# A change to a kernel

A Trainium2 kernel in raw Bass. Each change is traced through the code before it is run; then its result is given, and at the end why.

## The inputs

From the reference program:

~~~python
kernel_name = 'mk_gnn_resnorm_d2_gnn_r16_554ca6'
~~~

The reference program's inputs, by name, type and shape:

~~~text
x: float32 [6250, 256]
src: int32 [100000]
dst: int32 [100000]
edge_type_3: int32 [100000]
node_type_4: int32 [6250]
L0_gnn_W: float32 [256, 256]
L1_gnn_W_Q: float32 [3, 4, 8, 32, 32]
L1_gnn_W_K: float32 [3, 4, 8, 32, 32]
L1_gnn_W_V: float32 [3, 4, 8, 32, 32]
L1_gnn_W_E: float32 [3, 3, 8, 32, 32]
L1_gnn_mu: float32 [3, 8, 3]
L1_gnn_Wo: float32 [3, 256, 256]
L1_gnn_bo: float32 [3, 256]
L1_gnn_ln1_g: float32 [3, 256]
L1_gnn_ln1_b: float32 [3, 256]
L1_gnn_ln2_g: float32 [3, 256]
L1_gnn_ln2_b: float32 [3, 256]
L1_gnn_w1: float32 [3, 256, 1024]
L1_gnn_b1: float32 [3, 1024]
L1_gnn_w2: float32 [3, 1024, 256]
L1_gnn_b2: float32 [3, 256]
L1_gnn_out_g: float32 [256]
L1_gnn_out_b: float32 [256]
~~~

## The kernel

This version passes the check below. Parts that the changes do not touch are left out, as marked.

~~~python
import concourse.bass as bass
from concourse import mybir
from contextlib import ExitStack
F32 = mybir.dt.float32
I32 = mybir.dt.int32
BF16 = mybir.dt.bfloat16
U8 = mybir.dt.uint8
ALU = mybir.AluOpType
ACT = mybir.ActivationFunctionType
AX = mybir.AxisListType
PE_ENGINE = mybir.EngineType.PE
DVE_ENGINE = mybir.EngineType.DVE
ACT_ENGINE = mybir.EngineType.Activation
P = 128
N, E, D = 6250, 100000, 256
LAYERS, HEADS, HD = 3, 8, 32
# ... lines 17 to 23 left out
TILES = 16
DUOS = TILES // 2
# ... lines 26 to 33 left out
GROUP = 2 * P
# ... lines 35 to 39 left out
UROW = HEADS * UHEAD
# ... lines 41 to 56 left out
def need(eng, sem, value):
    if isinstance(value, int) and value <= 0:
        return
    eng.wait_ge(sem, value)
# ... lines 61 to 95 left out
def constants(nc, g):
    with ExitStack() as ctx:
# ... lines 98 to 107 left out
        with nc.Block() as block:
# ... lines 109 to 116 left out
            def _(t):
                t.wait_ge(made, 6)
                t.wait_ge(masks, 3)
                t.transpose(g.ps[:, 0, 0:WINDOWS], type_rows_f[:], g.ident[0:WINDOWS, 0:WINDOWS]).then_inc(turned, 1)
            @block.gpsimd
            def _(pool):
                nc.gpsimd.memset(g.ident[:], 0.0).then_inc(made, 1)
                nc.gpsimd.memset(g.tile_hot[:], 1.0).then_inc(made, 1)
                pool.wait_ge(made, 2)
                nc.gpsimd.affine_select(out=g.ident[:], in_=g.ident[:], compare_op=ALU.not_equal, fill=1.0,
                                        base=0, pattern=[[-1, P]], channel_multiplier=1).then_inc(made, 1)
                nc.gpsimd.affine_select(out=g.tile_hot[:], in_=g.tile_hot[:], compare_op=ALU.is_ge, fill=0.0,
                                        base=0, pattern=[[-HEADS, TILES]], channel_multiplier=1).then_inc(made, 1)
                pool.wait_ge(made, 4)
                nc.gpsimd.affine_select(out=g.tile_hot[:], in_=g.tile_hot[:], compare_op=ALU.is_ge, fill=0.0,
                                        base=HEADS - 1, pattern=[[HEADS, TILES]],
# ... lines 133 to 136 left out
            def _(v):
# ... lines 138 to 143 left out
                v.tensor_single_scalar(diff[:], diff[:], HEADS - 1, ALU.bitwise_and).then_inc(masks, 1)
                v.wait_ge(masks, 1)
                v.tensor_single_scalar(g.same_head[:], diff[:], 0, ALU.is_equal).then_inc(masks, 1)
                v.tensor_scalar(g.minus_ident[:], g.ident[:], -1.0, None, ALU.mult)
# ... lines 148 to 155 left out
def index_tiles(nc, g):
    with ExitStack() as ctx:
# ... lines 158 to 242 left out
        with nc.Block() as block:
# ... lines 244 to 288 left out
            def _(t):
# ... lines 290 to 299 left out
                for c in range(CHUNKS):
                    t.wait_ge(place_ready, c + 1)
                    tr = t.transpose(ps[:, 2 + c // 4, (c % 4) * P:(c % 4 + 1) * P], place[:, c, :], g.ident[:])
# ... lines 303 to 318 left out
                for c in range(CHUNKS):
                    tr = t.transpose(ps[:, 4 + c // 4, (c % 4) * P:(c % 4 + 1) * P], deg_cols[:, c * P:(c + 1) * P], g.ident[:])
# ... lines 321 to 328 left out
                for rows, bank in ((src_f, 6), (kv_f, 2)):
                    for c in range(CHUNKS):
                        tr = t.transpose(ps[:, bank + c // 4, (c % 4) * P:(c % 4 + 1) * P], rows[:, c, :], g.ident[:])
# ... lines 332 to 366 left out
            def _(v):
# ... lines 368 to 396 left out
                then(v.tensor_reduce(count_col[:], probed_low[:], AX.X, ALU.add))
                then(v.scalar_tensor_tensor(out=end_col[:], in0=first[:], scalar=float(P), in1=count_col[:], op0=ALU.mult, op1=ALU.add))
                v.tensor_scalar(end_diag[:], g.ident[:, 0:WINDOWS], end_col[:], None, ALU.mult).then_inc(end_ready, 1)
# ... lines 400 to 414 left out
                then(v.tensor_reduce(tv[:, PAST], mask[:], AX.X, ALU.add))
# ... lines 416 to 419 left out
                then(v.tensor_reduce(tv[:, AT], mask[:], AX.X, ALU.add))
# ... lines 421 to 426 left out
                then(v.tensor_reduce(tv[:, PAST], mask[:], AX.X, ALU.add))
# ... lines 428 to 431 left out
                for c in range(CHUNKS):
                    d = v.tensor_scalar(wdiag[:, c, :], g.ident[:], tv[:, WIN_NEXT, c:c + 1], None, ALU.mult)
# ... lines 434 to 505 left out
                def table(tab, lots, words_each, part, word, lag, row, factor, offset):
                    words = tab[part:part + 1, 0:lots * words_each].rearrange("p (b c) -> p b c", c=words_each)
                    skip, turn = divmod(lag, LOT)
# ... lines 509 to 568 left out
                table(g.tab, LOTS, WORDS, 32, LOT, 2 * LAG_SUM, own, 512, first_bank)
                table(g.tab, LOTS, WORDS, 32, 2 * LOT, 2 * LAG_SUM, following, 512, first_bank)
                table(g.tab, LOTS, WORDS, 64, 0, LAG_EVAC, previous, 512, first_bank)
                table(g.tab, LOTS, WORDS, 64, LOT, LAG_EVAC, where[:, 0], UROW, UNREAD_ROW * UROW)
# ... lines 573 to 591 left out
def gcn_edges(nc, g):
    with ExitStack() as ctx:
# ... lines 594 to 603 left out
        hot8 = sb("gc_hot8", [P, 2, DUOS, GROUP], U8)
        hot_t8 = sb("gc_hot_t8", [P, 2, DUOS, GROUP], U8)
# ... lines 606 to 623 left out
        with nc.Block() as block:
            @block.sync
            def _(sp):
                def load_keys(i):
                    for b in range(2):
                        tiles = g.key_d[bass.ds(2 * TILES * i + TILES * b, TILES), :]
                        sp.dma_start(kt[:, b, :], tiles[:, None, :].to_broadcast([TILES, HEADS, P])).then_inc(keys_in[b], 16)
                def store_hots(i, b):
                    blk = 2 * i + b
                    need_apart(sp, hot8_made, DUOS * blk + DUOS)
                    sp.dma_start(g.hot_d[bass.ds(blk, 1)].rearrange("b p c -> (b p) c"),
                                 hot8[:, b].rearrange("p u e -> p (u e)")).then_inc(hot8_stored[b], 16)
                    need_apart(sp, hot_t8_made, DUOS * blk + DUOS)
                    sp.dma_start(g.hot_t_d[bass.ds(blk, 1)].rearrange("b p c -> (b p) c"),
# ... lines 638 to 662 left out
            def _(act):
# ... lines 664 to 670 left out
                def turn(i, last=False):
                    for k in range(2 if last else RING):
# ... lines 673 to 678 left out
                        if not last:
                            b, u = divmod(k, DUOS)
# ... lines 681 to 692 left out
            def _(t):
                def clear(bank):
                    return t.matmul(bank, g.zeros_b[:, 0:P], g.zeros_b[:, 0:D], start=True, stop=True, skip_group_check=True)
                def turn(i):
                    for k in range(RING):
# ... lines 698 to 707 left out
                        for j in range(2):
                            tr = t.transpose(g.ps[:, k % TURN_BANKS, j * P:(j + 1) * P], hot[:, k, j, :], g.ident[:])
# ... lines 710 to 729 left out
            def _(v):
# ... lines 731 to 783 left out
                def copy_columns(i, k):
                    b, u = divmod(k, DUOS)
# ... lines 786 to 851 left out
def gcn_nodes(nc, g):
    with ExitStack() as ctx:
# ... lines 854 to 874 left out
        with nc.Block() as block:
# ... lines 876 to 894 left out
            def _(t):
                t.wait_ge(w_in, 16)
                def emit(n, b, i):
                    if real(n):
                        t.wait_ge(scaled, n + 1)
                        need(t, copied, n)
                        for q in range(2 * windows_of(n)):
                            tr = t.transpose(ps[:, 0, q * P:(q + 1) * P], a[:, b, q // 2, (q % 2) * P:(q % 2 + 1) * P], g.ident[:])
# ... lines 903 to 936 left out
def project(nc, g, layer):
    with ExitStack() as ctx:
# ... lines 939 to 945 left out
        wk = sb("pj_wk", [P, HEADS, HD])
        wkt = sb("pj_wkt", [HD, HEADS, P])
        we = sb("pj_we", [HD, EDGE_TYPES, HEADS, HD])
        mu = sb("pj_mu", [P, HEADS, EDGE_TYPES])
        w = sb("pj_w", [P, HEADS, PROJ, HD])
        x = sb("pj_x", [P, 2, D])
        xm = sb("pj_xm", [P, 2, HEADS, NODE_TYPES, HD])
        xmt = sb("pj_xmt", [P, 2, HEADS, P])
        ks = sb("pj_k", [P, 2, EDGE_TYPES, HEADS, HD])
        vs = sb("pj_v", [P, 2, HEADS, UHEAD])
# ... lines 956 to 971 left out
        with nc.Block() as block:
            @block.sync
            def _(sp):
# ... lines 975 to 978 left out
                sp.dma_start(mu[:].rearrange("p h t -> p (h t)"),
                             g.mu[bass.ds(layer, 1)].rearrange("a h t -> a (h t)")
                             .to_broadcast([P, HEADS * EDGE_TYPES])).then_inc(k_in, 16)
# ... lines 982 to 997 left out
            def _(t):
                t.wait_ge(k_in, 16 * (NODE_TYPES + 2))
                for h in range(HEADS):
                    tr = t.transpose(ps[0:HD, h // 4, (h % 4) * P:(h % 4 + 1) * P], wk[:, h, :], g.ident[:])
                tr.then_inc(kt_turned, 1)
                t.wait_ge(kt_copied, 1)
                for h in range(HEADS):
# ... lines 1005 to 1007 left out
                def turn(n, b):
                    t.wait_ge(masked, n + 1)
                    need(t, copied, n)
                    for h in range(HEADS):
                        tr = t.transpose(ps[:, h // 4, (h % 4) * P:(h % 4 + 1) * P],
                                         xm[:, b, h].rearrange("p t d -> p (t d)"), g.ident[:])
# ... lines 1014 to 1042 left out
                for t in range(NODE_TYPES):
                    rows = slice(t * HD, (t + 1) * HD)
                    for dram, dest in ((g.w_q, w[rows, :, 0, :]), (g.w_v, w[rows, :, 1, :])):
                        act.dma_start(dest, dram[bass.ds(layer, 1), t].rearrange("a h d e -> (a d) h e")).then_inc(w_in, 16)
                act.wait_ge(kt_turned, 1)
                act.copy(wkt[:].rearrange("p (b h) n -> p b (h n)", b=2), ps[0:HD, 0:2, :]).then_inc(kt_copied, 1)
                def copy(n, b):
                    act.wait_ge(turned, n + 1)
                    need(act, mixed, n - 1)
                    act.copy(xmt[:, b].rearrange("p (k h) n -> p k (h n)", k=2), ps[:, 0:2, :]).then_inc(copied, 1)
                def out(i, b):
                    n = 2 * i + b
                    act.wait_ge(mixed, n + 1)
                    need(act, stored[b], 32 * i)
                    for k, heads in enumerate(BANK_HEADS):
                        act.copy(vs[:, b, heads[0]:heads[-1] + 1, 0:HD], bank(b, k)[:, :, 1, :]).then_inc(out_v, 1)
                act.wait_ge(ones_set, 1)
                copy(0, 0)
                load(1, 0)
                copy(1, 1)
                load(1, 1)
                out(0, 0)
                def turn(i, more=2):
                    copy(2 * i, 0)
                    load(i + 1, 0)
                    out(i - 1, 1)
                    copy(2 * i + 1, 1)
                    if more == 2:
                        load(i + 1, 1)
                    out(i, 0)
                with act.Fori(1, TURNS - 2) as i:
                    turn(i)
                turn(TURNS - 2, more=1)
                copy(FILLED - 1, 0)
                out(TURNS - 2, 1)
                out(TURNS - 1, 0)
            @block.gpsimd
            def _(pool):
                nc.gpsimd.memset(vs[:, :, :, HD:UHEAD], 1.0).then_inc(ones_set, 1)
                def mask(i, b):
                    n = 2 * i + b
                    shape = [P, HEADS, NODE_TYPES, HD]
                    types = g.type_hot[:, bass.ds(n, 1), :][:, :, :, None].to_broadcast(shape)
                    pool.wait_ge(x_in[b], 16 * i + 16)
                    need(pool, turned, n - 1)
                    nc.gpsimd.tensor_tensor(xm[:, b],
                                    x[:, b, :].rearrange("p (h d) -> p h d", h=HEADS)[:, :, None, :].to_broadcast(shape),
                                    types, ALU.mult).then_inc(masked, 1)
                mask(0, 0)
                mask(0, 1)
                with pool.Fori(1, TURNS - 1) as i:
                    mask(i, 0)
                    mask(i, 1)
                mask(TURNS - 1, 0)
            @block.vector
            def _(v):
                v.wait_ge(k_in, 16 * (NODE_TYPES + 2))
                v.tensor_scalar(mu[:], mu[:], float(HD) ** -0.5, None, ALU.mult).then_inc(mu_scaled, 1)
                def out(i, b):
                    n = 2 * i + b
                    need(v, stored[b], 32 * i)
                    for k, heads in enumerate(BANK_HEADS):
                        q_row = g.sums[:, bass.ds(UROW * (n + 2) + heads[0] * HD, len(heads) * HD)]
                        v.wait_ge(out_v, 3 * n + k + 1)
                        v.tensor_copy(ks[:, b, :, heads[0]:heads[-1] + 1, :].rearrange("p t h e -> p h t e"),
                                      bank(b, k)[:, :, 2:PROJ, :])
                        d = v.tensor_copy(q_row.rearrange("p (h e) -> p h e", e=HD), bank(b, k)[:, :, 0, :])
                    d.then_inc(out_k, 1)
                v.wait_ge(w_mixed, 1)
                v.wait_ge(mu_scaled, 1)
                for half in range(2):
                    shape = [P, 4, EDGE_TYPES, HD]
                    d = v.tensor_tensor(w[:, 4 * half:4 * half + 4, 2:PROJ, :],
                                        ps[:, 2 + half, 0:4 * EDGE_TYPES * HD].rearrange("p (h t e) -> p h t e", h=4, t=EDGE_TYPES),
                                        mu[:, 4 * half:4 * half + 4, :, None].to_broadcast(shape), ALU.mult)
                d.then_inc(w_ready, 1)
                with v.Fori(1, TURNS) as i:
                    out(i - 1, 0)
                    out(i - 1, 1)
                out(TURNS - 1, 0)
# ... lines 1123 to 1135 stand in the diff
    def __init__(self, nc, ctx):
        def sb(name, shape):
            return ctx.enter_context(nc.sbuf_tensor(name, shape, F32))
        self.wo = sb("nw_wo", [P, 2, D])
        self.w1 = sb("nw_w1", [P, 2, HIDDEN])
        self.w2 = sb("nw_w2", [P, HC, D])
        self.b1_row = sb("nw_b1_row", [HC, P])
        self.rows = sb("nw_rows", [P, 6, D])
        self.loaded = ctx.enter_context(nc.semaphore("nw_loaded"))
def attention_edges(nc, g, layer, nw):
    with ExitStack() as ctx:
        def sb(name, shape, dt=F32):
            return ctx.enter_context(nc.sbuf_tensor(name, shape, dt))
        def sem(name):
            s = ctx.enter_context(nc.semaphore(name))
            sems.append(s)
            return s
        sems = []
        kv = sb("at_kv", [P, 2 * RING, SLOT])
        stage = sb("at_stage", [P, 2, 2 * RING], I32)
        prod = sb("at_prod", [P, 2, GROUP * 2])
        wv = sb("at_wv", [P, WRING, 2, UROW])
        hot = sb("at_hot", [P, HRING, 2, P])
        hot_t = sb("at_hot_t", [P, HRING, 2, P])
        hot8 = sb("at_hot8", [P, 2, DUOS, GROUP], U8)
        hot_t8 = sb("at_hot_t8", [P, 2, DUOS, GROUP], U8)
        rec = sb("at_rec", [P, 2, REC])
        score = sb("at_score", [P, 2, TILES, HEADS])
        weight = sb("at_weight", [P, 2, TILES, HEADS])
        floor = sb("at_floor", [P, P])
        run = sb("at_run", [P, P])
        top = sb("at_top", [P, P])
        ends = sb("at_ends", [P, CROSS])
        seen = sb("at_seen", [P, 2, CROSS])
        ends_max = sb("at_ends_max", [P, 2, 2])
        fall = sb("at_fall", [P, 1])
        fall_row = sb("at_fall_row", [P, P])
        top_first = sb("at_top_first", [P, P])
        top_all = sb("at_top_all", [P, P])
        fade = sb("at_fade", [P, 2, HEADS])
        faded_sums = sb("at_faded_sums", [P, UROW])
        rec_in = [sem(f"at_rec_in{b}") for b in range(2)]
        hot_in = [sem(f"at_hot_in{b}") for b in range(2)]
        hot_t_in = [sem(f"at_hot_t_in{b}") for b in range(2)]
        staged = sem("at_staged")
        (t_cast, h_cast, q_ready, multiplied, scored, weighed, weighed_too, summed, evacuated, cleared) = (
            sem("at_t_cast"), sem("at_h_cast"), sem("at_q_ready"), sem("at_multiplied"), sem("at_scored"),
            sem("at_weighed"), sem("at_weighed_too"), sem("at_summed"), sem("at_evacuated"), sem("at_cleared"))
        (scores_turned, softened, ends_ready, crossed, tops_ready, lowered, faded, weights_ready, merging, merged) = (
            sem("at_scores_turned"), sem("at_softened"), sem("at_ends_ready"), sem("at_crossed"),
            sem("at_tops_ready"), sem("at_lowered"), sem("at_faded"),
            sem("at_weights_ready"), sem("at_merging"), sem("at_merged"))
        ps = g.ps
        flat = ps[:].rearrange("p b c -> p (b c)")
        QRING, SOFT_BANK = 4, 4
        landed_before = 32 * TURNS * (layer + 1)
        def soft(at, width):
            return ps[:, SOFT_BANK, at:at + width]
        SCORES_AT, ENDS_AT, FADE_AT = 0, P, 176
        def steps(i, emit):
            for k in range(RING):
                def at(lag, k=k):
                    n = RING * i + (k - lag)
                    if isinstance(n, int) and not 0 <= n < PAIRS:
                        return None
                    return n, (k - lag) % RING, i + (k - lag) // RING
                emit(k, at)
        def soft_block(i, k, stage, back=1):
            if k % DUOS != stage:
                return None
            b = 2 * i + k // DUOS - back
            if isinstance(b, int) and not 0 <= b < BLOCKS:
                return None
            return b, (k // DUOS - back) % 2
        def all_turns(eng, turn):
            turn(0)
            turn(1)
            with eng.Fori(2, TURNS) as i:
                turn(i)
            turn(TURNS)
        def block_words(part, engine, i, k, tops):
            return load_words(nc, g.tab[part:part + 1], engine, 4 * WORDS * i + (k // LOT_DUOS) * WORDS, tops)
        with nc.Block() as block:
            @block.sync
            def _(sp):
                def load_columns(i, b):
                    blk = 2 * i + b
                    need_apart(sp, t_cast, DUOS * (blk - 1))
                    sp.dma_start(hot_t8[:, b].rearrange("p u e -> p (u e)"),
                                 g.hot_t_d[bass.ds(blk, 1)].rearrange("b p c -> (b p) c")).then_inc(hot_t_in[b], 16)
                def load_rows(i, b):
                    blk = 2 * i + b
                    need_apart(sp, h_cast, DUOS * (blk - 1))
                    sp.dma_start(hot8[:, b].rearrange("p u e -> p (u e)"),
                                 g.hot_d[bass.ds(blk, 1)].rearrange("b p c -> (b p) c")).then_inc(hot_in[b], 16)
                def load_record(i, b):
                    blk = 2 * i + b
                    need_apart(sp, tops_ready, blk - 1)
                    sp.dma_start(rec[:, b, :], g.rec_d[bass.ds(blk, 1)].rearrange("b p r -> (b p) r")).then_inc(rec_in[b], 16)
# ... lines 1235 to 1245 left out
                    sp.dma_start(nw.rows[:, k, :], dram[bass.ds(layer, 1), :].to_broadcast([P, D])).then_inc(nw.loaded, 16)
                sp.dma_start(nw.b1_row[:], g.b1[bass.ds(layer, 1)].rearrange("a (c k) -> (a c) k", c=HC)).then_inc(nw.loaded, 16)
                sp.dma_start(nw.w1[:], g.w1[bass.ds(layer, 1)].rearrange("a (c k) n -> k (a c) n", c=2)).then_inc(nw.loaded, 16)
                sp.dma_start(nw.w2[:], g.w2[bass.ds(layer, 1)].rearrange("a (c k) n -> k (a c) n", c=HC)).then_inc(nw.loaded, 16)
                with sp.Fori(1, TURNS - 1) as i:
                    block_of(i, 0)
                    block_of(i, 1)
                block_of(TURNS - 1, 0)
                block_of(TURNS - 1, 1, last=True)
            @block.gpsimd
            def _(pool):
                def fetch(k, j, index):
                    nc.gpsimd.indirect_dma_start(
                        kv[:, 2 * k + j, :], None, g.tab_d.rearrange("t n c -> (t n) c"),
                        bass.IndirectOffsetOnAxis(index, 0)).then_inc(g.landed[k], 16)
                gather_tiles(nc, pool, g.idx_kv, stage, staged, (weighed, weighed_too), fetch)
            @block.scalar
            def _(act):
                def evacuate(t, words, w, first_of_block=None):
                    source, dest = flat[:, bass.ds(words[w], UROW)], g.sums[:, bass.ds(words[LOT + w], UROW)]
                    act.lower_ap(source)
                    act.lower_ap(dest)
                    if first_of_block is not None:
                        need(act, merged, first_of_block - 1)
                    need(act, summed, t)
                    need_apart(act, evacuated, t)
                    act.copy(dest, source).then_inc(evacuated, 1)
                def emit(k, at, i, words):
                    if k % LOT_DUOS == 0:
                        words[:] = block_words(64, ACT_ENGINE, i, k, EVAC_TOPS)
                    u, w = k % DUOS, 2 * (k % LOT_DUOS)
                    if now := at(LAG_EVAC // 2 + 1):
                        n, slot, turn = now
                        evacuate(2 * n + 1, words, w)
                    if now := at(LAG_WEIGH):
                        n, slot, turn = now
                        par, place = divmod(slot, DUOS)
                        if place == 0:
                            act.wait_ge(hot_in[par], 16 * turn + 16)
                        need(act, summed, 2 * (n - HRING + 1))
                        act.copy(hot[:, slot % HRING].rearrange("p j e -> p (j e)"), hot8[:, par, place, :]).then_inc(h_cast, 1)
                    if now := at(LAG_EVAC // 2):
                        n, slot, turn = now
                        evacuate(2 * n, words, w + 1, 2 * turn + slot // DUOS if slot % DUOS == 0 else None)
                    if now := at(0):
                        n, slot, turn = now
                        b = slot // DUOS
                        if u == 0:
                            act.wait_ge(hot_t_in[b], 16 * turn + 16)
                        need(act, q_ready, n - HRING + 1)
                        act.copy(hot_t[:, slot % HRING].rearrange("p j e -> p (j e)"), hot_t8[:, b, u, :]).then_inc(t_cast, 1)
                    if blk := soft_block(i, k, SOFT_WEIGHTS):
                        b, par = blk
                        act.wait_ge(lowered, b + 1)
                        need(act, merged, b - 1)
                        act.activation(fade[:, par, :], soft(FADE_AT, HEADS), ACT.Exp).then_inc(faded, 1)
                        need(act, weighed, DUOS * (b - 1))
                        act.activation(weight[:, par], soft(SCORES_AT, P).rearrange("p (t h) -> p t h", h=HEADS),
                                       ACT.Exp).then_inc(weights_ready, 1)
                    if now := at(LAG_WEIGH):
                        n, slot, turn = now
                        par, place = divmod(slot, DUOS)
                        if place == 0:
                            act.wait_ge(weights_ready, 2 * turn + par + 1)
                        need(act, summed, 2 * (n - WRING + 1))
                        for j in range(2):
                            d = act.activation(wv[:, slot % WRING, j, SPLIT * UHEAD:UROW], kv[:, 2 * slot + j, D + SPLIT * UHEAD:SLOT], ACT.Copy,
                                               scale=weight[:, par, 2 * place + j, SPLIT:HEADS])
                        d.then_inc(weighed_too, 1)
                words = []
                def turn(i):
                    steps(i, lambda k, at: emit(k, at, i, words))
                act.wait_ge(cleared, 1)
                all_turns(act, turn)
                evacuate(NT, words, LOT - 1)
            @block.tensor
            def _(t):
                def clear(bank):
                    return t.matmul(bank, g.zeros_b[:, 0:P], g.zeros_b[:], start=True, stop=True, skip_group_check=True)
                def emit(k, at, i, words):
                    if k % LOT_DUOS == 0:
                        words[:] = block_words(32, PE_ENGINE, i, k, PE_TOPS)
                    w = 2 * (k % LOT_DUOS)
                    if now := at(LAG_SUM):
                        n, slot, turn = now
                        own = [flat[:, bass.ds(words[LOT + w + j], UROW)] for j in range(2)]
                        following = [flat[:, bass.ds(words[2 * LOT + w + j], UROW)] for j in range(2)]
                        for ap in own + following:
                            t.lower_ap(ap)
                        t.wait_ge(weighed, n + 1)
                        t.wait_ge(weighed_too, n + 1)
                        t.wait_ge(h_cast, n + 1)
                        for j in range(2):
                            t.matmul(own[j], hot[:, slot % HRING, j, :], wv[:, slot % WRING, j, :],
                                     start=False, stop=True, skip_group_check=True).then_inc(summed, 1)
                            need(t, evacuated, 2 * n + j)
                            clear(following[j])
                    if now := at(LAG_Q):
                        n, slot, turn = now
                        q_rows = [g.sums[:, bass.ds(words[w + j], D)] for j in range(2)]
                        for ap in q_rows:
                            t.lower_ap(ap)
                        t.wait_ge(t_cast, n + 1)
                        need(t, multiplied, n - QRING + 1)
                        for j in range(2):
                            mm = t.matmul(ps[:, slot % QRING, j * D:(j + 1) * D], hot_t[:, slot % HRING, j, :], q_rows[j],
                                          start=True, stop=True)
                        mm.then_inc(q_ready, 1)
                    if blk := soft_block(i, k, SOFT_TURN):
                        b, par = blk
                        t.wait_ge(scored, DUOS * (b + 1))
                        need(t, weights_ready, b)
                        t.transpose(soft(SCORES_AT, P), score[:, par].rearrange("p t h -> p (t h)"),
                                    g.ident[:]).then_inc(scores_turned, 1)
                    if blk := soft_block(i, k, SOFT_CROSS):
                        b, par = blk
                        t.wait_ge(ends_ready, b + 1)
                        t.matmul(soft(ENDS_AT, CROSS), g.same_head[:], ends[:], start=True, stop=True).then_inc(crossed, 1)
                    if blk := soft_block(i, k, SOFT_OUT):
                        b, par = blk
                        t.wait_ge(tops_ready, b + 1)
                        t.matmul(soft(FADE_AT, HEADS), fall_row[:], g.ident[:, 0:HEADS], start=True, stop=True)
                        t.matmul(soft(SCORES_AT, P), g.ident[:], score[:, par].rearrange("p t h -> p (t h)"),
                                 start=True, stop=False)
                        t.matmul(soft(SCORES_AT, P), top_all[:], g.minus_ident[:],
                                 start=False, stop=True).then_inc(lowered, 1)
                def turn(i):
                    words = []
                    steps(i, lambda k, at: emit(k, at, i, words))
                for bank in range(SUM_BANKS):
                    d = clear(ps[:, SUM_BANK + bank, 0:UROW])
                d.then_inc(cleared, 1)
                all_turns(t, turn)
            @block.vector
            def _(v):
                def fade_sums(b, par):
                    to, before = load_words(nc, g.tab[0:1], DVE_ENGINE, 2 * b, [ROW_TOP, ROW_TOP])
                    to, before = g.sums[:, bass.ds(to, UROW)], g.sums[:, bass.ds(before, UROW)]
                    v.lower_ap(to)
                    v.lower_ap(before)
                    v.wait_ge(faded, b + 1)
                    need(v, merged, b)
                    v.wait_ge(evacuated, TILES * (b + 1) + 1)
                    v.tensor_tensor(faded_sums[:].rearrange("p (h e) -> p h e", h=HEADS),
                                    before.rearrange("p (h e) -> p h e", h=HEADS),
                                    fade[:, par, :, None].to_broadcast([P, HEADS, UHEAD]), ALU.mult).then_inc(merging, 1)
                    return to
                def add_first(b, par, to):
                    first = (FIRST_ROW + par) * UROW
                    v.wait_ge(merging, b + 1)
                    v.tensor_tensor(to, faded_sums[:], g.sums[:, first:first + UROW], ALU.add).then_inc(merged, 1)
                def emit(k, at, i):
                    score_now, weigh_now = at(LAG_SCORE), at(LAG_WEIGH)
                    maxima, across = soft_block(i, k, SOFT_TURN), soft_block(i, k, SOFT_CROSS)
                    merge = soft_block(i, k, MERGE, 3)
                    if merge:
                        b, par = merge
                        to = fade_sums(b, par)
                    if score_now:
                        n, slot, turn = score_now
                        v.wait_ge(q_ready, n + 1)
                        v.wait_ge(g.landed[slot], landed_before + 32 * turn + 32)
                        keys = kv[:, 2 * slot:2 * slot + 2, 0:D]
                        v.tensor_tensor(prod[:, slot % 2].rearrange("p (j c) -> p j c", j=2),
                                        ps[:, slot % QRING, :].rearrange("p (j c) -> p j c", j=2), keys,
                                        ALU.mult).then_inc(multiplied, 1)
                    if across:
                        b, par = across
                        v.wait_ge(crossed, b + 1)
                        need(v, lowered, b)
                        shape = [P, 2, CROSS]
                        v.tensor_tensor(seen[:], soft(ENDS_AT, CROSS)[:, None, :].to_broadcast(shape),
                                        rec[:, par, REC_CROSS:REC_CARRY].rearrange("p (k c) -> p k c", k=2),
                                        ALU.add).then_inc(softened, 1)
                    if weigh_now:
                        n, slot, turn = weigh_now
                        par, w = divmod(slot, DUOS)
                        if w == 0:
                            v.wait_ge(weights_ready, 2 * turn + par + 1)
                        need(v, summed, 2 * (n - WRING + 1))
                        v.tensor_tensor(wv[:, slot % WRING, :, 0:SPLIT * UHEAD].rearrange("p j (h e) -> p j h e", h=SPLIT),
                                        kv[:, 2 * slot:2 * slot + 2, D:D + SPLIT * UHEAD].rearrange("p j (h e) -> p j h e", h=SPLIT),
                                        weight[:, par, 2 * w:2 * w + 2, 0:SPLIT, None].to_broadcast([P, 2, SPLIT, UHEAD]),
                                        ALU.mult).then_inc(weighed, 1)
                    if maxima:
                        b, par = maxima
                        v.wait_ge(scores_turned, b + 1)
                        v.wait_ge(rec_in[par], 8 * (b - par) + 16)
                        need(v, crossed, b)
                        v.tensor_tensor(ends[:, CROSS - 1:CROSS], g.tile_hot[:, TILES - 1:TILES],
                                        ends_max[:, 1 - par, 1:2], ALU.mult)
                        v.tensor_scalar(floor[:], soft(SCORES_AT, P), FLOOR, None, ALU.max).then_inc(softened, 1)
                    if across:
                        b, par = across
                        v.wait_ge(softened, 7 * b + 5)
                        v.tensor_reduce(ends_max[:, par, :], seen[:], AX.X, ALU.max).then_inc(softened, 1)
                    if score_now:
                        n, slot, turn = score_now
                        par, w = divmod(slot, DUOS)
                        v.wait_ge(multiplied, n + 1)
                        if w == 0:
                            need(v, lowered, 2 * turn + par - 1)
                        v.tensor_reduce(score[:, par, 2 * w:2 * w + 2, :],
                                        prod[:, slot % 2].rearrange("p (j h e) -> p j h e", j=2, h=HEADS),
                                        AX.X, ALU.add).then_inc(scored, 1)
                    if merge:
                        b, par = merge
                        add_first(b, par, to)
                    if maxima:
                        b, par = maxima
                        v.wait_ge(softened, 7 * b + 2)
                        v.tensor_tensor_scan(run[:], rec[:, par, REC_PEN:REC_PEN + P], floor[:], 0.0, ALU.add,
                                             ALU.max).then_inc(softened, 1)
                    if across:
                        b, par = across
                        v.wait_ge(softened, 7 * b + 6)
                        v.tensor_tensor(fall[:], soft(ENDS_AT + CROSS - 1, 1), ends_max[:, par, 0:1],
                                        ALU.subtract).then_inc(softened, 1)
                        v.scalar_tensor_tensor(out=top_first[:], in0=rec[:, par, REC_FIRST:REC_FIRST + P],
                                               scalar=ends_max[:, par, 0:1], in1=top[:], op0=ALU.add,
                                               op1=ALU.max).then_inc(softened, 1)
                    if maxima:
                        b, par = maxima
                        v.wait_ge(softened, 7 * b + 3)
                        v.tensor_tensor_scan(top[:, ::-1], rec[:, par, REC_PEN + P:REC_PEN:-1], run[:, ::-1], 0.0,
                                             ALU.add, ALU.max).then_inc(softened, 1)
                        v.wait_ge(softened, 7 * b + 4)
                        shape = [P, 2, TILES]
                        v.tensor_tensor(ends[:, 0:2 * TILES].rearrange("p (k t) -> p k t", k=2),
                                        g.tile_hot[:, None, :].to_broadcast(shape),
                                        top[:, ::P - 1][:, :, None].to_broadcast(shape), ALU.mult).then_inc(ends_ready, 1)
                    if across:
                        b, par = across
                        v.wait_ge(softened, 7 * b + 7)
                        v.tensor_scalar(fall_row[:], g.iota[:], rec[:, par, REC_CARRY:REC_CARRY + 1], fall[:],
                                        ALU.is_equal, ALU.mult)
                        v.wait_ge(softened, 7 * b + 8)
                        v.scalar_tensor_tensor(out=top_all[:], in0=rec[:, par, REC_LAST:REC_LAST + P],
                                               scalar=ends_max[:, par, 1:2], in1=top_first[:], op0=ALU.add,
                                               op1=ALU.max).then_inc(tops_ready, 1)
                def turn(i):
                    steps(i, lambda k, at: emit(k, at, i))
                v.memset(ends_max[:], 0.0).then_inc(softened, 1)
                v.wait_ge(softened, 1)
                all_turns(v, turn)
                add_first(BLOCKS - 1, (BLOCKS - 1) % 2, fade_sums(BLOCKS - 1, (BLOCKS - 1) % 2))
        end_phase(nc, sems)
def attention_nodes(nc, g, layer, nw):
    with ExitStack() as ctx:
        def sb(name, shape, dt=F32):
            return ctx.enter_context(nc.sbuf_tensor(name, shape, dt))
        def sem(name):
            s = ctx.enter_context(nc.semaphore(name))
            sems.append(s)
            return s
        sems = []
        wo, w1, w2, b1_row, rows, w_in = nw.wo, nw.w1, nw.w2, nw.b1_row, nw.rows, nw.loaded
        sems.append(w_in)
        b1 = sb("an_b1", [P, HC])
        x = sb("an_x", [P, 2, 2, D])
        some = sb("an_some", [P, 2, 2, HEADS])
        part = sb("an_part", [P, 2, 2, HEADS])
        a = sb("an_a", [P, 2, 2, D])
        at = sb("an_at", [P, 2, 2, P])
        xb = sb("an_xb", [P, 2, 2, D])
        y = sb("an_y", [P, 2, D])
        yn = sb("an_yn", [P, 2, D])
        yg = sb("an_yg", [P, 2, D])
        zn = sb("an_zn", [P, 2, D])
        zg = sb("an_zg", [P, 2, D])
        scratch = NormTiles(sb, "an")
        x1 = sb("an_x1", [P, 2, 2, D])
        x1b = sb("an_x1b", [P, 2, 2, D])
        x1t = sb("an_x1t", [P, 2, 2, P])
        ht = sb("an_ht", [P, HC, 2 * P])
        out = sb("an_out", [P, 2, 2, D])
        x_in = [sem(f"an_x_in{b}") for b in range(2)]
        stored = [sem(f"an_stored{b}") for b in range(2)]
        (b1_turned, b1_copied, shared, averaged, a_turned, a_copied, attended, vec1, x1_ready, x1_turned, x1_copied,
         hidden, activated, fed, vec2, normed, x_biased, x1_biased, gained) = (
            sem("an_b1_turned"), sem("an_b1_copied"), sem("an_shared"), sem("an_averaged"), sem("an_a_turned"),
            sem("an_a_copied"), sem("an_attended"), sem("an_vec1"), sem("an_x1_ready"), sem("an_x1_turned"),
            sem("an_x1_copied"), sem("an_hidden"), sem("an_activated"), sem("an_fed"), sem("an_vec2"), sem("an_normed"),
            sem("an_x_biased"), sem("an_x1_biased"), sem("an_gained"))
        CHAIN1 = 2 + NORM_SIGNALS
        CHAIN2 = 1 + NORM_SIGNALS
        BO, LN1_G, LN1_B, B2, LN2_G, LN2_B = range(6)
        ps = g.ps
        with nc.Block() as block:
# ... lines 1535 to 1548 left out
            def _(t):
                t.wait_ge(w_in, 16 * 10)
                t.transpose(ps[:, 2, 0:HC], b1_row[:], g.ident[0:HC, 0:HC]).then_inc(b1_turned, 1)
                t.wait_ge(b1_copied, 1)
                def emit(n, b, i):
                    if real(n):
                        t.wait_ge(averaged, n + 1)
                        need(t, a_copied, n)
                        for q in range(2 * windows_of(n)):
                            tr = t.transpose(ps[:, 0, q * P:(q + 1) * P], a[:, b, q // 2, (q % 2) * P:(q % 2 + 1) * P], g.ident[:])
# ... lines 1559 to 1567 left out
                    if real(n - 1):
# ... lines 1569 to 1571 left out
                        for c in range(2):
                            for w in range(wins):
                                q = 2 * c + w
                                tr = t.transpose(ps[:, 2, q * P:(q + 1) * P], x1[:, 1 - b, w, c * P:(c + 1) * P], g.ident[:])
# ... lines 1576 to 1634 left out
            def _(v):
                v.wait_ge(w_in, 16 * 10)
                def average(n, b):
                    sums = g.sums[:, bass.ds(2 * UROW * n + UROW, 2 * UROW)].rearrange("p (w h e) -> p w h e", w=2, h=HEADS)
# ... lines 1639 to 1643 left out
                    v.tensor_tensor(a[:, b].rearrange("p w (h e) -> p w h e", h=HEADS),
                                    sums[:, :, :, 0:HD],
                                    part[:, b, :, :, None].to_broadcast([P, 2, HEADS, HD]), ALU.mult).then_inc(averaged, 1)
# ... lines 1647 to 1795 left out
def gnn_kernel(nc, ins, out):
# ... lines 1797 to 1806 left out
    g.hot_d = dram("hot_rows", (BLOCKS, P, DUOS * GROUP), U8)
    g.hot_t_d = dram("hot_columns", (BLOCKS, P, DUOS * GROUP), U8)
# ... lines 1809 to 1812 left out
    with ExitStack() as ctx:
# ... lines 1814 to 1816 left out
        g.ident = sb("ident", [P, P])
        g.minus_ident = sb("minus_ident", [P, P])
# ... lines 1819 to 1831 left out
        with nc.sbuf_tensor("before", [P, BLOCKS], F32) as g.before, \
# ... lines 1833 to 1861 left out
~~~

## The check

Each version is built for the chip and then run in the instruction-level simulator with its race detector on. The run must end, and the outputs must be finite and agree with the reference within bounds. A version can fail by a data race, a semaphore race, a deadlock, NaN or inf, wrong values, a read of memory that it has not written, or a refusal by the build. The simulator fills memory that was never written with NaN and refuses most reads of bytes that still belong to an earlier tile.

## Change 1, to the kernel above

~~~diff
--- before.py
+++ after.py
@@ -1123,13 +1123,13 @@
         end_phase(nc, sems)
 LAG_Q = 1
 LAG_SCORE = 3
-LAG_WEIGH = 14
-LAG_SUM = 15
-LAG_EVAC = 31
+LAG_WEIGH = 13
+LAG_SUM = 14
+LAG_EVAC = 29
 SPLIT = 7
 HRING = 4
 WRING = 4
-SOFT_TURN, SOFT_CROSS, SOFT_OUT, SOFT_WEIGHTS = 3, 4, 5, 6
+SOFT_TURN, SOFT_CROSS, SOFT_OUT, SOFT_WEIGHTS = 2, 3, 4, 5
 MERGE = 0
 HC = HIDDEN // P
 class NodeWeights:
~~~

### Trace

1. The diff has one hunk of module constants.
 - LAG_WEIGH goes 14→13. It touches wv, hot, `weighed`, `weighed_too`, `h_cast`.
 - LAG_SUM goes 15→14. It touches the PE sum matmuls, `summed`, and the table lag 2*LAG_SUM, 30→28.
 - LAG_EVAC goes 31→29. It touches the ScalarE evacuations, `evacuated`, and the table lag.
 - SOFT_TURN, SOFT_CROSS, SOFT_OUT, SOFT_WEIGHTS go 3,4,5,6→2,3,4,5. They touch the softmax bank (SOFT_BANK 4), `scores_turned`, `softened`, `ends_ready`, `crossed`, `tops_ready`, `lowered`, `faded`, `weights_ready`.

2. Sizes. TILES = 16 gives DUOS = 8. A turn covers blocks 2i and 2i+1, so RING = 16. `4 * WORDS * i + (k // LOT_DUOS) * WORDS` means four lots a turn, so LOT_DUOS = 4 and LOT = 8. Write m = 16i + k for the step.

3. Do the table lags still match the words read? PE at step m sums tile 2(m-14)+j using the word for position 2m+j, a lag of 28 = 2*LAG_SUM. ScalarE evacuates 2(m-15)+1 = 2m-29 at position 2m, and 2(m-14) = 2m-28 at position 2m+1, a lag of 29 both times. `divmod(lag, LOT)` gives (3,4) and (3,5) in place of (3,6) and (3,7). The main loop agrees with the tables; the filling body of `table` is left out.

4. The closing `evacuate(NT, words, LOT - 1)` is different. With, say, TURNS = 25 and 50 blocks, NT = 800; the lines that set them are left out. Under lag 31, tile 800 stood at position 831, word 7 of its lot, which is LOT-1. Under lag 29 it stands at position 829, word 5, while the call still reads word 7. That names the entry two tiles beyond. What is stored there depends on left-out lines, so this is a real mismatch with an unseen consequence, met only at the end of an attention layer.

5. When is a block fully scored? `score_now` is at(LAG_SCORE), n = m - 3. Pair 7, the last of block 0, is handled at m = 10. The stage test in `soft_block` is `k % DUOS != stage` with b = 2i + k // DUOS - 1. With SOFT_TURN = 2, k = 2 in turn 0 gives b = -1, hence None; k = 10 gives b = 0. The turning of block 0 and the scoring of pair 7 now fall in the same step. With stage 3 the turning stood at m = 11, one step later.

6. Does the order inside the VectorE `emit` permit that? At m = 10 the stream holds, in order:
 - the multiply for pair 7 (`multiplied` becomes 8);
 - no `across` work: k = 10 is stage 2, SOFT_CROSS is 3;
 - no weigh work, since 10 - 13 < 0;
 - `maxima`: `v.wait_ge(scores_turned, b + 1)`, that is scores_turned ≥ 1;
 - only afterwards `v.tensor_reduce(score[...])` for pair 7 with `.then_inc(scored, 1)`.
 At the wait, reduces for pairs 0 to 6 have been issued, so `scored` can reach at most 7.

7. Who raises `scores_turned`? Only the PE transpose under SOFT_TURN, after `t.wait_ge(scored, DUOS * (b + 1))`, which is scored ≥ 8. The only increment of `scored` is that reduce. PE therefore needs the eighth reduce, which stands behind the VectorE wait, and VectorE needs the transpose. The Trainium skill states that the VectorE queue is strict FIFO, so the reduce cannot pass the wait. The cycle is closed.

8. Could an earlier stall or another increment change this? PE at m = 10 first issues the query matmul for n = 9, needing multiplied ≥ 6, which holds. `q_ready` ≥ 8 for VectorE came at m = 8. ScalarE's cast of pair 10 needs q_ready ≥ 7, also met. The sums at lag 14 and evacuations at 14 and 15 have not begun. Nothing else touches `scored` or `scores_turned`, so the circle is reached on every schedule.

9. Remaining stages. SOFT_CROSS, SOFT_OUT and SOFT_WEIGHTS keep one-step spacing, and LAG_WEIGH 13 = 8 + 5 matches SOFT_WEIGHTS for place 0, where ScalarE issues the weights before waiting on them. These are consistent, but block 0 never reaches them.

10. Weighing. The circle at m = 10 of the first attention layer is certain and precedes the last-evacuation mismatch of step 4. The forecast is a deadlock between VectorE and TensorE over `scored` and `scores_turned`.

Verdict before the run: it deadlocks (chance of passing: 2 in 100).

### Result

The version deadlocked.

~~~text
DeadlockException: Deadlock detected!
simulate(): machine quiescent with 12 timeline(s) still parked — deadlock:
  Core 0: DVE waits for PE, PE waits for DVE.
  The program has branches, so an instruction said to be still to come may never run.
  Core 0: DVE is stuck at I-11702 (EventSemaphore, just before kernel.py:1435): at_scores_turned (Sem227) is 0 and must be >= 1. PE I-9142 (Matmult, kernel.py:1358) would add 1, but PE is stuck at it; 5 more instructions would add to it.
  Core 0: PE is stuck at I-9142 (Matmult, kernel.py:1358): at_scored (Sem221) is 7 and must be >= 8. DVE I-11667 (TensorReduce, kernel.py:1448) adds 1 on each pass of its loop, and DVE is stuck in that loop at I-11702; 47 more instructions would add to it.
  Core 0: PL is stuck at I-6046 (EventSemaphore, just before kernel.py:1258): at_weighed (Sem222) is 0 an
~~~

## Trying a fix

Steps 5 to 7 found this fault. DVE holds `at_scores_turned` at 0, needing 1; PE holds `at_scored` at 7, needing 8. `SOFT_TURN` at 2 set it off. The eighth reduce must precede the maxima wait, which keeps all new lags. Step 4's closing word is mended too: `(NT + LAG_EVAC) % LOT` is 5.

~~~diff
--- before.py
+++ after.py
@@ -1318,5 +1318,5 @@
                 act.wait_ge(cleared, 1)
                 all_turns(act, turn)
-                evacuate(NT, words, LOT - 1)
+                evacuate(NT, words, (NT + LAG_EVAC) % LOT)
             @block.tensor
             def _(t):
@@ -1428,4 +1428,13 @@
                                         weight[:, par, 2 * w:2 * w + 2, 0:SPLIT, None].to_broadcast([P, 2, SPLIT, UHEAD]),
                                         ALU.mult).then_inc(weighed, 1)
+                    if score_now:
+                        n, slot, turn = score_now
+                        par, w = divmod(slot, DUOS)
+                        v.wait_ge(multiplied, n + 1)
+                        if w == 0:
+                            need(v, lowered, 2 * turn + par - 1)
+                        v.tensor_reduce(score[:, par, 2 * w:2 * w + 2, :],
+                                        prod[:, slot % 2].rearrange("p (j h e) -> p j h e", j=2, h=HEADS),
+                                        AX.X, ALU.add).then_inc(scored, 1)
                     if maxima:
                         b, par = maxima
@@ -1440,13 +1449,4 @@
                         v.wait_ge(softened, 7 * b + 5)
                         v.tensor_reduce(ends_max[:, par, :], seen[:], AX.X, ALU.max).then_inc(softened, 1)
-                    if score_now:
-                        n, slot, turn = score_now
-                        par, w = divmod(slot, DUOS)
-                        v.wait_ge(multiplied, n + 1)
-                        if w == 0:
-                            need(v, lowered, 2 * turn + par - 1)
-                        v.tensor_reduce(score[:, par, 2 * w:2 * w + 2, :],
-                                        prod[:, slot % 2].rearrange("p (j h e) -> p j h e", j=2, h=HEADS),
-                                        AX.X, ALU.add).then_inc(scored, 1)
                     if merge:
                         b, par = merge
~~~

At m = 10 the reduce of pair 7 needs only its own multiply, so `scored` reaches 8 before VectorE waits for the transpose. Later stages keep one step between them, and a block's first reduce needs a `lowered` count reached about seven steps earlier. The last evacuation reads word 5, where tile `NT` stands under lag 29. The open risk is the left-out filling of the table, and whether the left-out graph convolution code shares its lags. Chance of passing: 77 in 100.

The patched version passed the check.

The run confirms that the reordered reduce breaks the cycle on the simulator; the patched version was not run on a chip. The patch cures the fault and keeps every new constant. It takes the `floor` and `ends_max` work out from between the multiply and the reduce that waits for it, and the reduce out from between that work and the later waits on `softened`. `LAG_SCORE = 2` was not tried; by the printed lines it would put the reduce of pair 7 at step 9, ahead of the wait at step 10. The closing-word hunk, resting on the left-out `NT` and body of `table`, was not tested alone.

## Why change 1 failed

The rule comes from the code: within `emit`, the reduce that completes a block's `scored` count must be issued before VectorE waits for a transpose that needs that count. If both fall in one step, their order in the text decides. Before the change the wait came at step 11, one step after the reduce, so that order did not matter.

The closing `evacuate` has a rule of its own: to name tile `NT`'s own entry in the lot loaded last, its word must be the tile's position under `LAG_EVAC`, modulo `LOT`. The old lag made that `LOT - 1`.

A chip would hang too: the Trainium skill gives VectorE a strict FIFO, and for TensorE allows only weight loads to move ahead, so neither wait can be passed. This is not run on a chip.

The trace in hindsight. The forecast of the deadlock was right, and steps 5 to 7 decided it. Step 4 rested on left-out lines: the body of `table`, and the unprinted values behind "TURNS = 25" and "NT = 800". The failing run stopped before that call. The patched version reads the word that step 4's arithmetic asks for and passes, which agrees with step 4 but does not show that `LOT - 1` would have failed. Step 3's doubt about the fill of `table` is eased by the same pass, since the patched version keeps all three new lags.

To carry over. When a pipeline stage or lag constant is changed, compute the step at which the last producer of the counted semaphore is issued, and check whether the same in-order engine meets a wait that depends on that count before it, in an earlier step or earlier in the same step.
